# A change to a kernel

A Trainium2 kernel in Tile for eight cores. Each change is traced through the code before it is run; then its result is given, and at the end why.

## The inputs

From the reference program:

~~~python
kernel_name = 'mk_xattn_ffn_d2_seqx_r4_c03969'
~~~

The reference program's inputs, by name, type and shape, before any split over the cores:

~~~text
x: bfloat16 [64, 128, 256]
ctx_1024: bfloat16 [64, 128, 256]
L0_xattn_igate_w: bfloat16 [4, 768]
L0_xattn_igate_b: bfloat16 [4]
L0_xattn_fgate_w: bfloat16 [4, 768]
L0_xattn_fgate_b: bfloat16 [4]
L0_xattn_out_w: bfloat16 [256]
L0_ffn_weight: bfloat16 [256, 256]
L1_xattn_Wq: bfloat16 [256, 256]
L1_xattn_Wkv: bfloat16 [256, 512]
L1_ffn_w_gate: bfloat16 [1024, 256]
L1_ffn_w_up: bfloat16 [1024, 256]
L1_ffn_w_down: bfloat16 [256, 1024]
~~~

## The kernel

This version passes the check below.

~~~python
import numpy as np
from concourse import mybir
from concourse.libnrt import get_dma_mask_from_physical, logical_to_physical_core_id
A = mybir.AluOpType
F = mybir.ActivationFunctionType
X = mybir.AxisListType
ET = mybir.EngineType
BF = mybir.dt.bfloat16
F32 = mybir.dt.float32
F16 = mybir.dt.float16
NB = 8
S = 128
E = 256
NH = 4
DH = 64
INNER = 1024
LN_EPS = 1e-5
NEG = -1.0e30
R16 = 1536.0
R8 = 192.0
def input_shard_spec():
    shard = (("core_a", "core_b", "hbm"), None, None)
    rows = (("core_a", "core_b", "hbm"), None)
    return {"x": shard, "ctx_1024": shard, "L1_ffn_w_gate": rows, "L1_ffn_w_up": rows,
            "L1_ffn_w_down": (None, ("core_a", "core_b", "hbm"))}
def _phys(arm, rank):
    base = arm.logical - arm.logical % 8
    return logical_to_physical_core_id(base + rank, arm.node_id_4, trn_type="TRN2")
def _mask(arm, src, dst):
    return get_dma_mask_from_physical(_phys(arm, src), _phys(arm, dst))
def kernel(tc, ins, outs):
    nc = tc.nc
    V, AC, PL, PE, SP = nc.vector, nc.scalar, nc.gpsimd, nc.tensor, nc.sync
    with tc.sbuf_pool(name="sb", bufs=1) as sb, tc.psum_pool(name="ps", bufs=1) as pp:
        def T(name, shape, dt=BF):
            return sb.tile(shape, dt, name=name)
        def R(tag, shape, dt=BF, bufs=2):
            return sb.tile(shape, dt, name=tag, tag=tag, bufs=bufs)
        def mm2(name="mm2", dt=F32):
            return pp.tile([128, 2, 512], dt, name=name, tag="A", bufs=3)
        def tp(name="tp", dt=BF):
            return pp.tile([128, 4, 128], dt, name=name, tag="B", bufs=2)
        def sm(shape, name="sm", dt=F32):
            return pp.tile(shape, dt, name=name, tag="B", bufs=2)
        x = T("x", [128, NB, E])
        c = T("c", [128, NB, E])
        xr = ins["x"].rearrange("b s e -> s b e")
        cr = ins["ctx_1024"].rearrange("b s e -> s b e")
        AC.dma_start(out=c[:, 0:4], in_=cr[:, 0:4])
        SP.dma_start(out=x[:, 0:4], in_=xr[:, 0:4])
        AC.dma_start(out=c[:, 4:8], in_=cr[:, 4:8])
        SP.dma_start(out=x[:, 4:8], in_=xr[:, 4:8])
        AC.preload_act_table_set("natural_log_exp_and_others")
        gw = T("gw", [8, 3 * E])
        SP.dma_start(out=gw[0:4], in_=ins["L0_xattn_igate_w"][:, :])
        SP.dma_start(out=gw[4:8], in_=ins["L0_xattn_fgate_w"][:, :])
        gb = T("gb", [1, 2, NH])
        for j, nm in enumerate(("L0_xattn_igate_b", "L0_xattn_fgate_b")):
            SP.dma_start(out=gb[:, j], in_=ins[nm][:].rearrange("(o h) -> o h", o=1))
        wf = T("wf", [128, 2, E])
        SP.dma_start(out=wf[:], in_=ins["L0_ffn_weight"].rearrange("(k p) i -> p k i", p=128))
        wl = T("wl", [128, 3, 2, 128])
        SP.dma_start(out=wl[:, 0].rearrange("p k i -> p (k i)"), in_=ins["L1_ffn_w_gate"][:, :])
        SP.dma_start(out=wl[:, 1].rearrange("p k i -> p (k i)"), in_=ins["L1_ffn_w_up"][:, :])
        SP.dma_start(out=wl[:, 2], in_=ins["L1_ffn_w_down"].rearrange("(k p) i -> p k i", p=128))
        wq = T("wq", [128, 2, E])
        SP.dma_start(out=wq[:], in_=ins["L1_xattn_Wq"].rearrange("(k p) i -> p k i", p=128))
        wkv = T("wkv", [128, 2, 2 * E])
        SP.dma_start(out=wkv[:], in_=ins["L1_xattn_Wkv"].rearrange("(k p) i -> p k i", p=128))
        wo = T("wo", [128, E])
        SP.dma_start(out=wo[:], in_=ins["L0_xattn_out_w"][:].rearrange("(o e) -> o e", o=1).broadcast_to([128, E]))
        idb = T("idb", [128, 128])
        PL.memset(idb[:], 0.0)
        PL.affine_select(idb[:], idb[:], pattern=[[-1, 128]], compare_op=A.not_equal,
                         fill=1.0, base=0, channel_multiplier=1)
        id32 = T("id32", [128, 128], F32)
        V.tensor_copy(id32[:], idb[:])
        idh = T("idh", [128, 128], F16)
        V.tensor_copy(idh[:], idb[:])
        cm = T("cm", [128, 128])
        V.memset(cm[:], 0.0)
        PL.affine_select(cm[:], cm[:], pattern=[[1, 128]], compare_op=A.is_ge,
                         fill=NEG, base=0, channel_multiplier=-1)
        ind = T("ind", [128, 32])
        V.memset(ind[64:128], 0.0)
        V.tensor_copy(ind[0:32], idb[0:32, 0:32])
        V.tensor_copy(ind[32:64], idb[32:64, 32:64])
        indm = T("indm", [128, 32])
        V.tensor_scalar(indm[:], ind[:], -1.0, None, A.mult)
        cen = T("cen", [128, 128])
        V.memset(cen[:], 0.0)
        V.memset(cen[0:64, 0:64], -1.0 / DH)
        V.memset(cen[64:128, 64:128], -1.0 / DH)
        V.tensor_tensor(cen[:], cen[:], idb[:], A.add)
        ones32 = T("ones32", [128, 128], F32)
        PL.memset(ones32[:], 1.0)
        oneb = T("oneb", [128, 128])
        PL.memset(oneb[:], 1.0)
        va = T("va", [128, NB, NH, DH + 1])
        PL.memset(va[:, :, :, DH:DH + 1], 1.0)
        wfa = T("wfa", [128, 2, E])
        kTa = T("kTa", [128, 2, NB, S])
        vv = T("vv", [128, NB, E + 1])
        PL.memset(vv[:, :, E:E + 1], 1.0)
        def rsqrt(dst, src, scale, bias):
            AC.activation(dst, src, F.Ln, scale=scale, bias=bias)
            AC.activation(dst, dst, F.Exp, scale=-0.5)
        def transpose_in(src, ident):
            t = tp(dt=src.dtype)
            for k in range(2):
                for b in range(2):
                    PE.transpose(t[:, k * 2 + b], src[:, b, k * 128:(k + 1) * 128], ident[:])
            return t[:].rearrange("p (k b) s -> p k b s", k=2)
        def a_copy(dst, src):
            AC.activation(dst, src, F.Copy)
        q = T("q", [128, NB, E])
        qT = T("qT", [128, 2, NB, S])
        cT = T("cT", [128, 2, NB, S])
        e8 = T("e8", [128, 32], F32)
        asp = T("asp", [128, 128])
        PL.memset(asp[64:128], 0.0)
        msp = T("msp", [128, 128])
        PL.memset(msp[64:128], 0.0)
        wsc = T("wsc", [128, 4], F32)
        wiv = T("wiv", [128, 4], F32)
        asum = T("asum", [128, 4], F32)
        alls = T("alls", [128, 8, 4], F32)
        mine = T("mine", [128, 3 * E])
        allw = T("allw", [128, 8, 3 * E])
        w1 = T("w1", [128, E])
        x1 = T("x1", [128, NB, E])
        x2 = T("x2", [128, NB, E])
        x3 = T("x3", [128, NB, E], F32)
        xqT = T("xqT", [128, 2, NB, S])
        sgx = T("sgx", [128, NB], F32)
        sux = T("sux", [128, NB], F32)
        wqT = T("wqT", [128, 2, 2, 128])
        wkT = T("wkT", [128, 2, 2, 128])
        def prologue():
            mvs, rss = [], []
            for g in range(2):
                st = T(f"st{g}", [128, 4, 6], F32)
                mv = T(f"mv{g}", [128, 4, 2], F32)
                rs = T(f"rs{g}", [128, 4], F32)
                for i in range(4):
                    V.bn_stats(st[:, i], x[:, 4 * g + i])
                for i in range(4):
                    V.bn_aggr(mv[:, i], st[:, i])
                for h in range(2):
                    sl = slice(4 * g + 2 * h, 4 * g + 2 * h + 2)
                    a_copy(cT[:, :, sl], transpose_in(c[:, sl], idb))
                rsqrt(rs[:], mv[:, :, 1], 1.0, LN_EPS)
                mvs.append(mv)
                rss.append(rs)
            gt = sm([128, 6, 8], "gt", BF)
            for k in range(6):
                PE.transpose(gt[:, k], gw[:, k * 128:(k + 1) * 128], idb[0:8, 0:8])
            gts = T("gts", [128, 6, 8], F32)
            gwt = T("gwt", [128, 4, 8])
            a_copy(gts[:], gt[:])
            jk = T("jk", [128, 512])
            for j, f in enumerate((wf[:].rearrange("p a b -> p (a b)"),) + tuple(
                    wl[:, k].rearrange("p a b -> p (a b)") for k in range(3))):
                AC.activation(jk[:, 0:f.shape[1]], f, F.Abs, accum_out=asum[:, j:j + 1])
            gps_ = mm2("gps")
            gps = gps_[:, 0, 0:64].rearrange("p (j b h) -> p j b h", j=2, b=NB)
            for g in range(2):
                for i in range(4):
                    V.tensor_scalar(q[:, 4 * g + i], x[:, 4 * g + i], mvs[g][:, i, 0:1], rss[g][:, i:i + 1],
                                    A.subtract, A.mult)
            V.tensor_copy(gwt[:, 0:2], gts[:, 0:2])
            V.tensor_tensor(gwt[:, 2:4], gts[:, 2:4], gts[:, 4:6], A.add)
            for j in range(2):
                PE.matmul(gps[:, j], lhsT=oneb[0:1], rhs=gb[:, j].unsqueeze(1).broadcast_to([1, NB, NH]),
                          start=(j == 0), stop=False, skip_group_check=True)
            for pr in range(4):
                sl = slice(2 * pr, 2 * pr + 2)
                (V.tensor_copy if pr % 2 == 0 else a_copy)(qT[:, :, sl], transpose_in(q[:, sl], idb))
            for k in (2, 3, 0, 1):
                for b in range(NB):
                    src = cT[:, k - 2, b] if k >= 2 else qT[:, k, b]
                    PE.matmul(gps[:, :, b], lhsT=src, rhs=gwt[:, k].rearrange("p (j h) -> p j h", j=2),
                              start=False, stop=(b == NB - 1 and k == 1), skip_group_check=True)
            gsb = T("gsb", [128, 64], F32)
            V.tensor_copy(gsb[:], gps_[:, 0, 0:64])
            gp = mm2("gp")[0:64, 0, 0:128]
            PE.transpose(gp, gsb[:], id32[:])
            fab = T("fab", [32, 128], F32)
            AC.activation(fab[:], gp[32:64], F.Abs)
            AC.activation(fab[:], fab[:], F.Exp, scale=-1.0)
            AC.activation(fab[:], fab[:], F.Ln, bias=1.0)
            fmn = T("fmn", [32, 128], F32)
            V.tensor_scalar(fmn[:], gp[32:64], 0.0, None, A.min)
            V.tensor_copy(wqT[:], transpose_in(wq[:], idb))
            cs = T("cs", [32, 129], F32)
            V.memset(cs[:, 0:1], 0.0)
            V.tensor_tensor_scan(cs[:, 1:129], fmn[:], fab[:], 0.0, A.add, A.subtract)
            al = T("al", [32, 128], F32)
            V.tensor_tensor(al[:], gp[0:32], cs[:, 0:128], A.subtract)
            mx = T("mx", [32, 128], F32)
            V.tensor_tensor_scan(mx[:], al[:], al[:], -3.0e38, A.max, A.max)
            centred_values(0)
            V.tensor_copy(asp[0:32], al[:])
            V.tensor_copy(msp[0:32], mx[:])
            V.tensor_tensor(asp[32:64], al[:], asp[0:32], A.subtract)
            V.tensor_tensor(msp[32:64], mx[:], msp[0:32], A.subtract)
            en = T("en", [32, 128], F32)
            V.tensor_tensor(en[:], cs[:, 1:129], mx[:], A.add)
            V.tensor_scalar(en[:], en[:], -1.0, 25.0, A.mult, A.min)
            V.tensor_copy(wkT[:], transpose_in(wkv[:, :, 0:E], idb))
            AC.activation(en[:], en[:], F.Exp)
            return en
        def thresholds(en):
            ent = mm2("ent")[:, 0, 0:32]
            PE.transpose(ent, en[:], id32[0:32, 0:32])
            AC.activation(e8[:], ent, F.Copy, scale=8.0, bias=8.0e-8)
        def centred_values(h):
            vp = mm2("vc")
            vv4 = vp[:].rearrange("p i (b j d) -> p (i b) j d", b=2, j=2)
            for b in range(4):
                for j in range(2):
                    PE.matmul(vv4[:, b, j], lhsT=cT[:, j, 4 * h + b], rhs=cen[:], start=True, stop=True)
            a_copy(va[:, 4 * h:4 * h + 4, :, 0:DH], vp[:].rearrange("p i (b h d) -> p (i b) h d", b=2, h=NH))
        def ternary(f, j):
            V.tensor_scalar(f, f, wiv[:, j:j + 1], R8, A.mult, A.add)
            V.tensor_scalar(f, f, R8 + 1.0, R8 - 1.0, A.min, A.max)
        def linear0_weights():
            tot = sm([128, 1], "tot")
            PE.matmul(tot[:], lhsT=ones32[:], rhs=asum[:, 0:1], start=True, stop=True)
            V.tensor_scalar(wsc[:, 0:1], tot[:], 1.0 / (E * E), 1e-5, A.mult, A.max)
            V.reciprocal(wiv[:, 0:1], wsc[:, 0:1])
            ternary(wf[:].rearrange("p a b -> p (a b)"), 0)
            yield
            wfm = T("wfm", [128, 2], F32)
            V.tensor_reduce(wfm[:], wf[:], axis=X.X, op=A.add)
            V.tensor_scalar(wfm[:], wfm[:], 1.0 / E, None, A.mult)
            for k in range(2):
                V.tensor_scalar(wf[:, k], wf[:, k], wfm[:, k:k + 1], wsc[:, 0:1], A.subtract, A.mult)
            yield
            V.tensor_copy(wfa[:].rearrange("p k (a o) -> p k a o", a=2), transpose_in(wf[:], idb))
        def mlp_weights(cc):
            cc.wait_inc(cc.sems[0], 16, acquire=[alls[:]])
            tot = sm([128, 8, 4], "tot2")
            PE.matmul(tot[:].rearrange("p r j -> p (r j)"), lhsT=ones32[:],
                      rhs=alls[:].rearrange("p r j -> p (r j)"), start=True, stop=True)
            wts_ = T("wts_", [128, 3], F32)
            V.tensor_reduce(wts_[:], tot[:, :, 1:4].rearrange("p r j -> p j r"), axis=X.X, op=A.add)
            V.tensor_scalar(wsc[:, 1:4], wts_[:], 1.0 / (E * INNER), 1e-5, A.mult, A.max)
            V.reciprocal(wiv[:, 1:4], wsc[:, 1:4])
            yield
            for k in range(3):
                ternary(wl[:, k].rearrange("p a b -> p (a b)"), k + 1)
            yield
            for k in range(3):
                t = tp()
                for i in range(2):
                    PE.transpose(t[:, i], wl[:, k, i], idb[:])
                V.tensor_scalar(mine[:, k * E:(k + 1) * E], t[:, 0:2].rearrange("p a b -> p (a b)"), -R8, None, A.add)
            cc.remote_dma_broadcast_einops(allw[:], mine[:], remote_sem=cc.sems[1], repeat="R p f -> S p R f")
            cc.wait_inc(cc.sems[1], 16, acquire=[allw[:]])
        def keys_values():
            gq = mm2("gq")
            g32 = T("g32", [128, 2, E], F32)
            gsum = T("gsum", [128, 2], F32)
            gT = T("gT", [128, 2, E])
            for j in range(2):
                for k in range(2):
                    PE.matmul(gq[:, j, 0:E], lhsT=wkT[:, k, j], rhs=wqT[:, k].rearrange("p a b -> p (a b)"),
                              start=(k == 0), stop=(k == 1))
                AC.activation(g32[:, j], gq[:, j, 0:E], F.Copy, scale=1.0 / 16.0, accum_out=gsum[:, j:j + 1])
            yield
            V.tensor_scalar(gsum[:], gsum[:], -1.0 / E, None, A.mult)
            for j in range(2):
                V.tensor_scalar(gT[:, j], g32[:, j], gsum[:, j:j + 1], None, A.add)
            yield
            for h in range(2):
                vp = mm2("vp")
                vpv = vp[:].rearrange("p i (b e) -> p (i b) e", b=2)
                for i in range(4):
                    for j in range(2):
                        PE.matmul(vpv[:, i], lhsT=cT[:, j, 4 * h + i], rhs=wkv[:, j, E:2 * E],
                                  start=(j == 0), stop=(j == 1))
                a_copy(vv[:, 4 * h:4 * h + 4, 0:E], vpv)
                yield
            for i in range(2):
                kp = mm2("kp")
                for hf in range(2):
                    for j in range(2):
                        PE.matmul(kp[:, hf], lhsT=gT[:, j, i * 128:(i + 1) * 128],
                                  rhs=cT[:, j, 4 * hf:4 * hf + 4].rearrange("p b s -> p (b s)"),
                                  start=(j == 0), stop=(j == 1))
                a_copy(kTa[:, i], kp[:].rearrange("p a (b s) -> p (a b) s", b=4))
                yield
        def transposed(src, name):
            t = transpose_in(src, idb)
            xT = R(name, [128, 2, 2, S])
            a_copy(xT[:], t)
            sT = R(name + "q", [128, 2, 2, S])
            AC.activation(sT[:], t, F.Square)
            su = sm([128, 2, 2], "su")
            for i in range(2):
                for j, o in enumerate((xT, sT)):
                    for k in range(2):
                        PE.matmul(su[:, j, i:i + 1], lhsT=o[:, k, i], rhs=oneb[:, 0:1], start=(k == 0), stop=(k == 1))
            m = R(name + "m", [128, 2], F32)
            z = R(name + "z", [128, 2], F32)
            V.tensor_scalar(m[:], su[:, 0], 1.0 / E, None, A.mult)
            V.tensor_tensor(m[:], m[:], m[:], A.mult)
            V.scalar_tensor_tensor(z[:], su[:, 1], 1.0 / E, m[:], A.mult, A.subtract)
            V.tensor_scalar(z[:], z[:], 0.0, None, A.max)
            return xT, z
        def sequence_pair(pr):
            bs = (2 * pr, 2 * pr + 1)
            sl = slice(2 * pr, 2 * pr + 2)
            dd = mm2("dd")
            qk = mm2("qk")
            for r in range(2):
                for i, b in enumerate(bs):
                    for j in range(2):
                        PE.matmul(qk[:, r, i * 256 + j * 128:i * 256 + (j + 1) * 128],
                                  lhsT=cT[64 * r:64 * r + 64, j, b], rhs=qT[64 * r:64 * r + 64, j, b],
                                  start=True, stop=True)
            for r in range(2):
                for i, b in enumerate(bs):
                    o2 = dd[:, r, i * 256:(i + 1) * 256]
                    PE.matmul(o2.rearrange("p (j s) -> p j s", j=2), lhsT=idb[:], rhs=cm[:].unsqueeze(1).broadcast_to([128, 2, 128]),
                              start=(i == 0), stop=False, skip_group_check=True)
                    for j in range(2):
                        row = 4 * b + 2 * j + r
                        o1 = dd[:, r, i * 256 + j * 128:i * 256 + (j + 1) * 128]
                        PE.matmul(o1, lhsT=asp[:], rhs=ind[:, row:row + 1].broadcast_to([128, 128]), start=False, stop=False, skip_group_check=True)
                        PE.matmul(o1, lhsT=indm[:, row:row + 1].broadcast_to([128, 128]), rhs=msp[:], start=False, stop=(i == 1 and j == 1), skip_group_check=True)
            de = R("r_de", [128, 2, 512])
            cc_ = R("r_cc", [128, 2, 512])
            AC.activation(de[:], dd[:], F.Exp)
            V.tensor_tensor(cc_[:], qk[:], de[:], A.mult)
            yield
            hc = R("r_hc", [128, 2, NH, DH])
            sq = R("r_sq", [128, 2, NH, DH])
            sa = R("r_sa", [128, 2, NH], F32)
            for i, b in enumerate(bs):
                hv = sm([128, NH, DH + 1], "hp")
                for h in range(NH):
                    j, r = h // 2, h % 2
                    PE.matmul(hv[:, h], lhsT=cc_[:, r, i * 256 + j * 128:i * 256 + (j + 1) * 128],
                              rhs=va[:, b, h], start=True, stop=True)
                a_copy(hc[:, i], hv[:, :, 0:DH])
                AC.activation(sa[:, i], hv[:, :, DH], F.Abs)
            AC.activation(sq[:], hc[:], F.Square)
            yield
            ss = R("r_ss", [128, 8], F32)
            nn = R("r_nn", [128, 8], F32)
            V.scalar_tensor_tensor(nn[:], sa[:].rearrange("p b h -> p (b h)"), 8.0e-8, e8[:, 8 * pr:8 * pr + 8], A.add, A.max)
            V.scalar_tensor_tensor(nn[:], nn[:], LN_EPS * DH, nn[:], A.mult, A.mult)
            V.tensor_reduce(ss[:], sq[:].rearrange("p b h d -> p (b h) d"), axis=X.X, op=A.add)
            V.tensor_tensor(nn[:], ss[:], nn[:], A.add)
            yield
            hs = R("r_hs", [128, 2, NH], F32)
            rsqrt(hs[:].rearrange("p b h -> p (b h)"), nn[:], 1.0 / DH, 0.0)
            t1 = R("r_t1", [128, 2, E])
            V.tensor_tensor(t1[:].rearrange("p b (h d) -> p b h d", h=NH), hc[:],
                            hs[:].unsqueeze(3).broadcast_to([128, 2, NH, DH]), A.mult)
            PL.tensor_tensor(t1[:], t1[:], w1[:].unsqueeze(1).broadcast_to([128, 2, E]), A.mult)
            PL.tensor_tensor(x1[:, sl], t1[:], x[:, sl], A.add)
            yield
            yield
            xT, z = transposed(x1[:, sl], "r_x1T")
            yield
            r = R("r_r1", [128, 2], F32)
            rsqrt(r[:], z[:], 1.0, LN_EPS)
            fo = sm([128, 2, E], "fo")
            for i in range(2):
                for k in range(2):
                    PE.matmul(fo[:, i], lhsT=xT[:, k, i], rhs=wfa[:, k], start=(k == 0), stop=(k == 1))
            for i in range(2):
                V.scalar_tensor_tensor(x2[:, 2 * pr + i], fo[:, i], r[:, i:i + 1], x1[:, 2 * pr + i], A.mult, A.add)
            yield
            xT, z = transposed(x2[:, sl], "r_x2T")
            yield
            r = R("r_r2", [128, 2], F32)
            rsqrt(r[:], z[:], 1.0, LN_EPS)
            sc = sm([128, 2, S], "sc")
            for i in range(2):
                for k in range(2):
                    PE.matmul(sc[:, i], lhsT=xT[:, k, i], rhs=kTa[:, k, 2 * pr + i], start=(k == 0), stop=(k == 1))
            nm = R("r_nm", [128, 2], F32)
            V.tensor_reduce(nm[:], sc[:], axis=X.X, op=A.max, negate=True)
            V.tensor_tensor(nm[:], nm[:], r[:], A.mult)
            pe_ = R("r_pe", [128, 2, S])
            for i in range(2):
                AC.activation(pe_[:, i], sc[:, i], F.Exp, scale=r[:, i:i + 1], bias=nm[:, i:i + 1])
            yield
            pt = tp()
            for i in range(2):
                PE.transpose(pt[:, i], pe_[:, i], idb[:])
            pT = R("r_pT1", [128, 2, S])
            V.tensor_copy(pT[:], pt[:, 0:2])
            yield
            av = mm2("av")
            for i in range(2):
                PE.matmul(av[:, i, 0:E + 1], lhsT=pT[:, i], rhs=vv[:, 2 * pr + i], start=True, stop=True)
            rc = R("r_rc", [128, 2], F32)
            V.reciprocal(rc[:], av[:, :, E])
            sm3 = R("r_sm3", [128, 2], F32)
            for i in range(2):
                b = 2 * pr + i
                V.scalar_tensor_tensor(x3[:, b], av[:, i, 0:E], rc[:, i:i + 1], x2[:, b], A.mult, A.add,
                                       accum_out=sm3[:, i:i + 1])
            V.tensor_scalar(sm3[:], sm3[:], -1.0 / E, None, A.mult)
            xc = R("r_xc", [128, 2, E], F32)
            for i in range(2):
                PL.tensor_scalar(xc[:, i], x3[:, 2 * pr + i], sm3[:, i:i + 1], None, A.add)
            yield
            sq3 = R("r_sq3", [128, 2], F32)
            jk = R("r_jk3", [128, E])
            for i in range(2):
                AC.activation(jk[:], x3[:, 2 * pr + i], F.Square, bias=sm3[:, i:i + 1], accum_out=sq3[:, i:i + 1])
            r3 = R("r_r3", [128, 2], F32)
            rsqrt(r3[:], sq3[:], 1.0 / E, LN_EPS)
            yield
            am = R("r_am", [128, 2], F32)
            V.tensor_reduce(am[:], xc[:], axis=X.X, op=A.max, apply_absolute_value=True)
            V.tensor_tensor(am[:], am[:], r3[:], A.mult)
            V.tensor_scalar(am[:], am[:], 1e-5, 1.0 / 127.0, A.max, A.mult)
            qs = R("r_qs", [128, 2], F32)
            V.reciprocal(qs[:], am[:])
            V.tensor_tensor(qs[:], qs[:], r3[:], A.mult)
            xq = R("r_xq", [128, 2, E], F16)
            for i in range(2):
                PL.tensor_scalar(xq[:, i], xc[:, i], qs[:, i:i + 1], R16, A.mult, A.add)
            PL.tensor_scalar(sgx[:, sl], am[:], wsc[:, 1:2], None, A.mult)
            PL.tensor_scalar(sux[:, sl], am[:], wsc[:, 2:3], None, A.mult)
            yield
            AC.activation(xqT[:, :, sl], transpose_in(xq[:], idh), F.Copy, bias=-R16)
        ys = {}
        def mlp(b):
            gg = mm2("gg")
            uu = mm2("uu")
            for dst, w in ((gg, 0), (uu, E)):
                for n in range(2):
                    for k in range(2):
                        PE.matmul(dst[:, n].rearrange("p (r o) -> p r o", r=4), lhsT=xqT[:, k, b],
                                  rhs=allw[:, 4 * n:4 * n + 4, w + k * 128:w + (k + 1) * 128],
                                  start=(k == 0), stop=(k == 1))
            sg = R("r_sg", [128, INNER])
            AC.activation(sg[:], gg[:].rearrange("p a b -> p (a b)"), F.Silu, scale=sgx[:, b:b + 1])
            yield
            p = R("r_p", [128, INNER])
            m1 = R("r_m1", [128, 1], F32)
            V.tensor_tensor_reduce(p[:], sg[:], uu[:].rearrange("p a b -> p (a b)"), sux[:, b:b + 1], 1e-5,
                                   A.mult, A.max, accum_out=m1[:])
            jn = R("r_jn", [128, INNER])
            m2 = R("r_m2", [128, 1], F32)
            V.tensor_scalar(jn[:], p[:], -1.0, m1[:], A.mult, A.max, accum_out=m2[:])
            qs = R("r_qp", [128, 1], F32)
            V.tensor_scalar(m2[:], m2[:], 1.0 / 127.0, None, A.mult)
            V.reciprocal(qs[:], m2[:])
            yc = R("r_yc", [128, 1], F32, bufs=4)
            V.tensor_scalar(yc[:], m2[:], wsc[:, 3:4], None, A.mult)
            pq = R("r_pq", [128, INNER], F16)
            V.tensor_scalar(pq[:], p[:], qs[:], R16, A.mult, A.add)
            yield
            pT = R("r_pT", [128, 8, 128])
            for h in range(2):
                t = tp(dt=F16)
                for k in range(4):
                    PE.transpose(t[:, k], pq[:, (4 * h + k) * 128:(4 * h + k + 1) * 128], idh[:])
                AC.activation(pT[:, 4 * h:4 * h + 4], t[:], F.Copy, bias=-R16)
            yield
            yp = sm([128, E], "yp")
            for k in range(8):
                PE.matmul(yp[:], lhsT=pT[:, k], rhs=allw[:, k, 2 * E:3 * E], start=(k == 0), stop=(k == 7))
            y = T(f"y{b}", [128, E])
            V.scalar_tensor_tensor(y[:], yp[:], yc[:], x3[:, b], A.mult, A.add)
            ys[b] = y
        def drive(plan):
            t = 0
            live = list(plan)
            while live:
                for item in list(live):
                    if t >= item[0]:
                        try:
                            next(item[1])
                        except StopIteration:
                            live.remove(item)
                t += 1
        order = {ET.DVE, ET.Activation, ET.PE}
        with tc.manual_schedule(engines=order):
            en = prologue()
        if True:
            PL.tensor_scalar(w1[:], wo[:], 1.0, None, A.add)
            with tc.collective(replica_groups=[list(range(8))], shared_outs=[alls[:], allw[:]], sems=2) as cc:
                cc.remote_dma_broadcast_einops(alls[:], asum[:], remote_sem=cc.sems[0], repeat="R p f -> S p R f")
                def once(f, *a):
                    f(*a)
                    yield
                pairs = [(3 * p, sequence_pair(p)) for p in range(4)]
                drive(pairs
                      + [(0, once(centred_values, 1)), (0, once(thresholds, en)), (1, linear0_weights()),
                         (2, keys_values()), (4, mlp_weights(cc))])
            drive([(b, mlp(b)) for b in range(NB)][::-1])
        gat = T("gat", [128, 8, NB, E])
        ov = outs[0].rearrange("(c b) s e -> s c b e", c=8)
        with tc.collective(replica_groups=[list(range(8))], shared_outs=[gat[:]], sems=NB) as cc:
            for arm in tc.SwitchCoreId([ET.Pool, ET.SP], n=256):
                r = arm.logical % 8
                if r == 0:
                    cc.wait_entry_barrier(synchronizes=[gat[:]])
                    n = sum(bin(_mask(arm, i, 0)).count("1") for i in range(1, 8))
                    for b in range(NB):
                        cc.wait_inc(cc.sems[b], n, acquire=[gat[:, :, b]])
                        SP.dma_start(out=ov[:, 0, b], in_=ys[b][:])
                        SP.dma_start(out=ov[:, 1:8, b], in_=gat[:, 1:8, b])
                else:
                    for b in range(NB):
                        cc.remote_dma(gat[:, r, b], ys[b][:], remote_sem=cc.sems[b],
                                      pid=_phys(arm, 0) % 8, routing_id=arm.pa.rid,
                                      dma_engine_mask=_mask(arm, r, 0))
~~~

## The check

Each version is built for the chip and then run in the instruction-level simulator with its race detector on. The run must end, and the outputs must be finite and agree with the reference within bounds. A version can fail by a data race, a semaphore race, a deadlock, NaN or inf, wrong values, a read of memory that it has not written, or a refusal by the build. The simulator fills memory that was never written with NaN and refuses most reads of bytes that still belong to an earlier tile. Tile gives a tile its slot at its first write; tiles of one tag take their slots in the order in which the code first writes them, while other ready work may be reordered; a deadlock over slots is found when the kernel is built.

## Change 1, to the kernel above

~~~diff
--- before.py
+++ after.py
@@ -128,6 +128,9 @@
         mine = T("mine", [128, 3 * E])
         allw = T("allw", [128, 8, 3 * E])
         w1 = T("w1", [128, E])
+        mhalf = T("mhalf", [128, 2], F32)
+        PL.memset(mhalf[:], -0.5)
+        exps = []
         x1 = T("x1", [128, NB, E])
         x2 = T("x2", [128, NB, E])
         x3 = T("x3", [128, NB, E], F32)
@@ -295,20 +298,16 @@
             t = transpose_in(src, idb)
             xT = R(name, [128, 2, 2, S])
             a_copy(xT[:], t)
-            sT = R(name + "q", [128, 2, 2, S])
-            AC.activation(sT[:], t, F.Square)
-            su = sm([128, 2, 2], "su")
-            for i in range(2):
-                for j, o in enumerate((xT, sT)):
-                    for k in range(2):
-                        PE.matmul(su[:, j, i:i + 1], lhsT=o[:, k, i], rhs=oneb[:, 0:1], start=(k == 0), stop=(k == 1))
+            return xT
+        def rstd_of_sums(name, sums, sqs):
             m = R(name + "m", [128, 2], F32)
             z = R(name + "z", [128, 2], F32)
-            V.tensor_scalar(m[:], su[:, 0], 1.0 / E, None, A.mult)
-            V.tensor_tensor(m[:], m[:], m[:], A.mult)
-            V.scalar_tensor_tensor(z[:], su[:, 1], 1.0 / E, m[:], A.mult, A.subtract)
+            V.scalar_tensor_tensor(m[:], sums[:], 1.0 / (E * E), sums[:], A.mult, A.mult)
+            V.scalar_tensor_tensor(z[:], sqs[:], 1.0 / E, m[:], A.mult, A.subtract)
             V.tensor_scalar(z[:], z[:], 0.0, None, A.max)
-            return xT, z
+            r = R(name + "r", [128, 2], F32)
+            rsqrt(r[:], z[:], 1.0, LN_EPS)
+            return r
         def sequence_pair(pr):
             bs = (2 * pr, 2 * pr + 1)
             sl = slice(2 * pr, 2 * pr + 2)
@@ -347,6 +346,9 @@
                 a_copy(hc[:, i], hv[:, :, 0:DH])
                 AC.activation(sa[:, i], hv[:, :, DH], F.Abs)
             AC.activation(sq[:], hc[:], F.Square)
+            hw = R("r_hw", [128, 2, E])
+            PL.tensor_tensor(hw[:], hc[:].rearrange("p b h d -> p b (h d)"),
+                             w1[:].unsqueeze(1).broadcast_to([128, 2, E]), A.mult)
             yield
             ss = R("r_ss", [128, 8], F32)
             nn = R("r_nn", [128, 8], F32)
@@ -358,27 +360,37 @@
             hs = R("r_hs", [128, 2, NH], F32)
             rsqrt(hs[:].rearrange("p b h -> p (b h)"), nn[:], 1.0 / DH, 0.0)
             t1 = R("r_t1", [128, 2, E])
-            V.tensor_tensor(t1[:].rearrange("p b (h d) -> p b h d", h=NH), hc[:],
+            V.tensor_tensor(t1[:].rearrange("p b (h d) -> p b h d", h=NH),
+                            hw[:].rearrange("p b (h d) -> p b h d", h=NH),
                             hs[:].unsqueeze(3).broadcast_to([128, 2, NH, DH]), A.mult)
-            PL.tensor_tensor(t1[:], t1[:], w1[:].unsqueeze(1).broadcast_to([128, 2, E]), A.mult)
-            PL.tensor_tensor(x1[:, sl], t1[:], x[:, sl], A.add)
-            yield
-            yield
-            xT, z = transposed(x1[:, sl], "r_x1T")
-            yield
+            V.tensor_tensor(x1[:, sl], t1[:], x[:, sl], A.add)
+            yield
+            st = R("r_st1", [128, 2, 6], F32)
+            mv = R("r_mv1", [128, 2, 2], F32)
+            for i in range(2):
+                V.bn_stats(st[:, i], x1[:, 2 * pr + i])
+            for i in range(2):
+                V.bn_aggr(mv[:, i], st[:, i])
             r = R("r_r1", [128, 2], F32)
-            rsqrt(r[:], z[:], 1.0, LN_EPS)
+            rsqrt(r[:], mv[:, :, 1], 1.0, LN_EPS)
+            xT = transposed(x1[:, sl], "r_x1T")
+            yield
             fo = sm([128, 2, E], "fo")
             for i in range(2):
                 for k in range(2):
                     PE.matmul(fo[:, i], lhsT=xT[:, k, i], rhs=wfa[:, k], start=(k == 0), stop=(k == 1))
-            for i in range(2):
-                V.scalar_tensor_tensor(x2[:, 2 * pr + i], fo[:, i], r[:, i:i + 1], x1[:, 2 * pr + i], A.mult, A.add)
-            yield
-            xT, z = transposed(x2[:, sl], "r_x2T")
-            yield
-            r = R("r_r2", [128, 2], F32)
-            rsqrt(r[:], z[:], 1.0, LN_EPS)
+            s2 = R("r_s2", [128, 2], F32)
+            q2 = R("r_q2", [128, 2], F32)
+            for i in range(2):
+                V.scalar_tensor_tensor(x2[:, 2 * pr + i], fo[:, i], r[:, i:i + 1], x1[:, 2 * pr + i], A.mult, A.add,
+                                       accum_out=s2[:, i:i + 1])
+            yield
+            xT = transposed(x2[:, sl], "r_x2T")
+            for i in range(2):
+                jk = R("r_jk2", [128, E])
+                AC.activation(jk[:], x2[:, 2 * pr + i], F.Square, accum_out=q2[:, i:i + 1])
+            r = rstd_of_sums("r_n2", s2, q2)
+            yield
             sc = sm([128, 2, S], "sc")
             for i in range(2):
                 for k in range(2):
@@ -388,13 +400,14 @@
             V.tensor_tensor(nm[:], nm[:], r[:], A.mult)
             pe_ = R("r_pe", [128, 2, S])
             for i in range(2):
-                AC.activation(pe_[:, i], sc[:, i], F.Exp, scale=r[:, i:i + 1], bias=nm[:, i:i + 1])
+                last = AC.activation(pe_[:, i], sc[:, i], F.Exp, scale=r[:, i:i + 1], bias=nm[:, i:i + 1])
+            exps.append(last)
             yield
             pt = tp()
             for i in range(2):
                 PE.transpose(pt[:, i], pe_[:, i], idb[:])
             pT = R("r_pT1", [128, 2, S])
-            V.tensor_copy(pT[:], pt[:, 0:2])
+            a_copy(pT[:], pt[:, 0:2])
             yield
             av = mm2("av")
             for i in range(2):
@@ -408,15 +421,16 @@
                                        accum_out=sm3[:, i:i + 1])
             V.tensor_scalar(sm3[:], sm3[:], -1.0 / E, None, A.mult)
             xc = R("r_xc", [128, 2, E], F32)
-            for i in range(2):
-                PL.tensor_scalar(xc[:, i], x3[:, 2 * pr + i], sm3[:, i:i + 1], None, A.add)
+            PL.tensor_scalar(xc[:, 0], x3[:, 2 * pr], sm3[:, 0:1], None, A.add)
+            AC.activation(xc[:, 1], x3[:, 2 * pr + 1], F.Identity, bias=sm3[:, 1:2])
             yield
             sq3 = R("r_sq3", [128, 2], F32)
-            jk = R("r_jk3", [128, E])
-            for i in range(2):
+            for i in range(2):
+                jk = R("r_jk3", [128, E])
                 AC.activation(jk[:], x3[:, 2 * pr + i], F.Square, bias=sm3[:, i:i + 1], accum_out=sq3[:, i:i + 1])
             r3 = R("r_r3", [128, 2], F32)
-            rsqrt(r3[:], sq3[:], 1.0 / E, LN_EPS)
+            PL.tensor_scalar(r3[:], sq3[:], 1.0 / E, LN_EPS, A.mult, A.add)
+            PL.tensor_tensor(r3[:], r3[:], mhalf[:], A.pow)
             yield
             am = R("r_am", [128, 2], F32)
             V.tensor_reduce(am[:], xc[:], axis=X.X, op=A.max, apply_absolute_value=True)
@@ -443,7 +457,10 @@
                                   rhs=allw[:, 4 * n:4 * n + 4, w + k * 128:w + (k + 1) * 128],
                                   start=(k == 0), stop=(k == 1))
             sg = R("r_sg", [128, INNER])
-            AC.activation(sg[:], gg[:].rearrange("p a b -> p (a b)"), F.Silu, scale=sgx[:, b:b + 1])
+            act = AC.activation(sg[:], gg[:].rearrange("p a b -> p (a b)"), F.Silu, scale=sgx[:, b:b + 1])
+            for e in exps:
+                tc.add_manual_dep(act.ins, e.ins.name, mybir.DependencyInfo(
+                    mybir.DependencyClass.NoSync, mybir.DependencyReason.DATA), reason="one table switch")
             yield
             p = R("r_p", [128, INNER])
             m1 = R("r_m1", [128, 1], F32)
@@ -496,8 +513,8 @@
                     yield
                 pairs = [(3 * p, sequence_pair(p)) for p in range(4)]
                 drive(pairs
-                      + [(0, once(centred_values, 1)), (0, once(thresholds, en)), (1, linear0_weights()),
-                         (2, keys_values()), (4, mlp_weights(cc))])
+                      + [(0, once(centred_values, 1)), (0, once(thresholds, en)), (0, linear0_weights()),
+                         (1, keys_values()), (3, mlp_weights(cc))])
             drive([(b, mlp(b)) for b in range(NB)][::-1])
         gat = T("gat", [128, 8, NB, E])
         ov = outs[0].rearrange("(c b) s e -> s c b e", c=8)
~~~

### Trace

1. The diff in order.
 - Hunk 1 adds `mhalf` [128, 2] F32, its `PL.memset(mhalf[:], -0.5)` and the Python list `exps`.
 - Hunk 2 removes the `sT` square, the PSUM tile `su` (tag B) and its matmuls. `transposed` returns only `xT`, and `rstd_of_sums` is new with tags name+m, z and r.
 - Hunk 3 adds `hw` (tag r_hw), a Pool product of `hc` and `w1`.
 - Hunk 4 reads `hw` in `t1`, moves the `x1` add to Vector, drops one `yield`, takes variance 1 from `bn_stats`, gives `x2` an `accum_out=s2`, and takes squares in ACT with `accum_out=q2`.
 - Hunk 5 collects the last Exp of each pair and moves the `pT` copy to ACT.
 - Hunk 6 splits `xc` between Pool and ACT, takes a `jk` per trip, and computes `r3` by Pool with `A.pow`.
 - Hunk 7 adds manual dependencies from each Silu to `exps`.
 - Hunk 8 starts three generators one tick earlier.

2. Tick order decides which write is traced before which read. At each tick `drive` visits pairs first, then the helpers. Pair 0 now runs:
 - t0 scores, t1 `hc`/`hw`, t2 `nn`, t3 `x1`, t4 bn and transpose, t5 `fo`, t6 `x2` transpose and `r_n2`;
 - t7 `sc`, t8 `pt`, t9 `av`, t10 `sq3`, t11 `am`, t12 `xqT`.

3. Is `wfa` written before `rhs=wfa[:, k]` at t5? `linear0_weights` starts at 0, its three segments are t0, t1 and t2, and the `wfa` copy falls in t2. That leaves three ticks.

4. Is `kTa` written before `rhs=kTa[:, k, 2 * pr + i]` at t7? `keys_values` starts at 1: g32 at t1, gT at t2, `vv` halves at t3 and t4, `kTa` halves at t5 and t6. Pairs come first within a tick, so a write at t7 would have been too late; the last write is at t6. With the old start of 2 it would have been t7, so the shift in hunk 8 is needed and is exact. `vv` is read at t9, after t4.

5. `wsc[:, 1:2]` is read at t11. `mlp_weights` starts at 3 and writes `wsc[:, 1:4]` in its first segment, at t3. `e8` is written by `thresholds` at t0 and read at t2. `va[:, 4:8]` is written at t0 and first read by pair 2 at t7. Pairs 1 to 3 run 3, 6 and 9 ticks later, so every margin grows.

6. `w1` is now read at t1 by the `hw` product. Its writer `PL.tensor_scalar(w1[:], wo[:], ...)` stands before the collective block and `drive`, on Pool as well. `mhalf` is filled before the prologue. Tile records these dependencies, so the separate Q7 cores are no gap; both reads also use the partitions their own core wrote.

7. Shapes. `hc[:].rearrange("p b h d -> p b (h d)")` is [128, 2, 256], equal to `hw` and to the broadcast `w1`. `t1` multiplies [128, 2, 4, 64] views by `hs` broadcast over 64. The result, hc·w1·hs, is the old product in another order, with one bf16 rounding in either form. The new Pool operands are all SBUF, so the ban on Pool in PSUM is kept: `hc`, `w1`, `hw`, `x3`, `sm3`, `xc`, `sq3`, `r3`, `mhalf`.

8. First variance: `bn_stats(st[:, i], x1[:, ...])` writes six columns and `bn_aggr` makes mean and variance, the prologue's own forms. `mv[:, :, 1]` is [128, 2], matching `r`.

9. Second variance: `m = (sums / E²) * sums` is mean², and `z = sqs / E - m`, clamped at 0. The old `su / E` squared is the same quantity. `s2` is taken in fp32 as x2 is formed, `q2` from the bf16 `x2`; the difference is rounding. Both accumulators are F32, so low-precision accumulation does not arise. In `scalar_tensor_tensor` only `fo` is PSUM and `x1` is SBUF, within the one-PSUM-input rule.

10. Can `r3` go NaN? `sq3 / E + LN_EPS` is at least 1e-5, and its power -0.5 is the wanted reciprocal root. Is `pow` with two tensors legal on Pool? The Trainium skill does not say; both inputs and the output are F32 SBUF of [128, 2]. Pool runs software kernels, so nothing printed refuses it, but this remains open as a build risk.

11. `AC.activation(xc[:, 1], ..., F.Identity, bias=sm3[:, 1:2])` gives x3 - mean, as the Pool half does. The Trainium skill, under ScalarE activation LUTs, says cheap functions such as identity are present in every table set. The two halves write disjoint columns, and `V.tensor_reduce(am[:], xc[:])` depends on both.

12. Rotating tags. `jk` taken inside the loops yields two tiles per pair over two slots; nothing reads them, so each is released after its ACT write. `r_hw` lives t1 to t3, `r_r1` t4 to t5, `s2` and `q2` t5 to t6, `r_n2r` t6 to t7. A successor pair comes three ticks later, with another slot. No holder waits for a later tile of its tag.

13. PSUM tags. B loses two `su` tiles per pair. The `tp` tile in `transposed` is read by `a_copy` alone and `fo` by the two vector ops in its tick; `sc` and `pt` likewise close within their ticks. A is unchanged in order: `av` of pair 3 precedes `gg` of mlp 0 in the code.

14. Does the Silu edge make a cycle? `exps` holds four entries once `drive(pairs ...)` ends, and `mlp` begins only after that. With the edge making Silu follow the Exps, every Exp and all its ancestors are earlier in the code, and `gg`, `uu` take A slots only after the pairs' tiles were first written. No Exp needs an mlp result. For the trip b=1, `uu1` waits for `gg0` to free, which waits for Silu 0, hence for Exp 3, which is upstream of all of them.

15. If the call meant the other direction, Exp would wait on Silu, which needs `xqT` from that Exp, a cycle. The call passes the later instruction as object and the earlier one by name, which fits a dependency recorded on the later. The printed lines do not prove it. Both are ACT instructions, so NoSync needs only queue order.

16. Space: `r_x1Tq` and `r_x2Tq` free 4096 bytes per partition; `r_hw` takes 2048, `r_jk2` 1024, and the small tiles some hundreds. The total shrinks. Semaphore counts and collective waits are untouched; `mlp_weights` only moves earlier, and `asum` and `alls` come from the prologue and its broadcast.

17. Weighing: all moved reads keep their writers ahead, the tightest being `kTa` at t6 against t7, closed by `(1, keys_values())`. The remaining risks are the edge direction and Pool `pow`, neither shown to fail. The forecast is a pass.

Verdict before the run: it passes the check (chance of passing: 83 in 100).

### Result

The version passed the check.

## Why change 1 passed

A near version read memory that it had not written, or went out of bounds:

~~~text
concourse.bass_interp.WorkerFailure: Worker process crashed during simulation: 1 (exit code 1), 2 (exit code 1), 4 (exit code 1), 5 (exit code 1), 6 (exit code 1), 7 (exit code 1), 8 (exit code 1)
Worker 1 raised RuntimeError: Attempt to read data for sbuf tensor kTa_157 (id: 26) accessed memory that's uninitialized
(The other workers' errors are in this exception's `raised`, and on stderr.)
~~~

From that version to this one:

~~~diff
--- before.py
+++ after.py
@@ -514,6 +514,6 @@
                 pairs = [(3 * p, sequence_pair(p)) for p in range(4)]
                 drive(pairs
-                      + [(0, once(centred_values, 1)), (0, once(thresholds, en)), (1, linear0_weights()),
-                         (2, keys_values()), (4, mlp_weights(cc))])
+                      + [(0, once(centred_values, 1)), (0, once(thresholds, en)), (0, linear0_weights()),
+                         (1, keys_values()), (3, mlp_weights(cc))])
             drive([(b, mlp(b)) for b in range(NB)][::-1])
         gat = T("gat", [128, 8, NB, E])
~~~

The place most easily broken is pair 0's read `rhs=kTa[:, k, 2 * pr + i]`. Hunk 4 removes one empty `yield` between the `x1` add and the transpose, so the `sc` matmuls move from tick 8 to tick 7.

`keys_values` spends six ticks: `g32`, `gT`, two `vv` halves, then `kTa[:, 0]` and `kTa[:, 1]`. Started at 2, as in the near version, it writes `kTa[:, 1]` at tick 7. `drive` advances the pairs first within a tick, so the read with k=1 is issued before any write of that half. No writer exists yet, so no dependency can be recorded. The message says just this: `kTa_157` "accessed memory that's uninitialized". That the half is `kTa[:, 1]` is likely; the message names only the tensor.

`(1, keys_values())` puts the last write at tick 6, one tick ahead. In the passing kernel, start 2 wrote at tick 7 and the read came at tick 8, so the extra `yield` protected it.

The rule comes from the code: program order of the generators decides whether a read has a writer. The other two start shifts are not needed for order: with the old starts `wfa` would be complete at tick 3 for a read at 5, and `wsc[:, 1:4]` written at tick 4 for a read at 11.

The trace in hindsight. The forecast was right. Step 4 decided it, and its tick counts recount correctly, including the failure with start 2.

Step 7 is false in "one bf16 rounding in either form": each product is rounded to bf16 twice, old `t1` on both writes, new `hw` and then `t1`. Step 13 is false in "A is unchanged in order": the first `kp` now precedes pair 2's `dd` and `qk` (tick 5 against 6; formerly both at 6, pairs first), and pair 0's `av` now precedes pair 3's `dd`. Step 12 is loose on `q2`: its tile is named at tick 5 but first written at tick 6, so it holds a slot only from tick 6; nothing turns on it.

The pass settles step 10's guess on Pool `A.pow` and step 15's on the direction of the manual dependency; on the chip they are not run.

To carry over. When a change removes a `yield` from a generator driven by ticks, recount the tick of each read against the last write by every helper generator, counting who advances first within a tick, and move the helpers' starts to match.
